# A change to a kernel

A Trainium2 kernel in raw Bass. Each change is traced through the code before it is run; then its result is given, and at the end why.

## The inputs

From the reference program:

~~~python
kernel_name = 'mk_adj_ffn_d2_adj_r2_7bce83'
~~~

The reference program's inputs, by name, type and shape:

~~~text
x: float32 [128, 64, 256]
adj: float32 [128, 64, 64]
nodemask: float32 [128, 64]
L0_gnn_Wqk: float32 [256, 512]
L0_gnn_Wv: float32 [256, 256]
L0_ffn_wg: float32 [256, 8]
L0_ffn_bg: float32 [8]
L0_ffn_w1: float32 [8, 256, 512]
L0_ffn_w3: float32 [8, 256, 512]
L0_ffn_w2: float32 [8, 512, 256]
L1_gnn_W1: float32 [256, 256]
L1_gnn_b1: float32 [256]
L1_gnn_W2: float32 [256, 256]
L1_gnn_b2: float32 [256]
L1_gnn_W3: float32 [256, 256]
L1_gnn_b3: float32 [256]
L1_ffn_Wg: float32 [256, 16]
L1_ffn_bg: float32 [16]
L1_ffn_We: float32 [16, 256, 256]
L1_ffn_be: float32 [16, 256]
~~~

## The kernel

This version passes the check below. Parts that the changes do not touch are left out, as marked.

~~~python
from contextlib import ExitStack
import concourse.bass as bass
# ... lines 3 to 8 stand in the diff
ACT = mybir.ActivationFunctionType
AX = mybir.AxisListType
P = 128
GRAPHS, NODES, D = 128, 64, 256
TOKENS = GRAPHS * NODES
TILES = TOKENS // P
GT = 4
GROUPS = TILES // GT
KD = D // P
E0, F0 = 8, 512
KF = F0 // P
E1 = 16
FG = 6
PART_T0 = (0, FG * GT)
PART_T = (FG * GT, TILES - FG * GT)
HT = max(PART_T)
MOST_PAD = E0 * (P - 1) // P
# ... lines 26 to 31 stand in the diff
ATT_SCALE = 1.0 / float(D) ** 0.5
CONST = {}
_at = 0
# ... lines 35 to 41 stand in the diff
def wait(eng, sem, value):
    if isinstance(value, int) and value <= 0:
        return
    eng.wait_ge(sem, value)
class At:
    def __init__(self, h, parity, shift=0):
        self.n = 2 * h + parity + shift
        self.slot = (parity + shift) % 2
        self.used = h + (parity + shift) // 2
def straight(first, last, body):
    for k in range(first, last):
        body(k // 2, k % 2)
def looped(eng, first, last, body):
    with eng.Fori(first // 2, last // 2, 1) as h:
        body(h, 0)
        body(h, 1)
def program(nc, x, adjT, maskT, wqkT, wv, wg0, bg0, w1, w3, w2, gw, gb, wg1, bg1, we, be, const, out):
    ctx = ExitStack()
    with ctx:
        def sb(name, shape, dt=F32):
            return ctx.enter_context(nc.sbuf_tensor(name, shape, dt))
        def sem(name):
            return ctx.enter_context(nc.semaphore(name))
        def dram(name, rows):
            return nc.dram_tensor(name, [rows, D], F32, kind="Internal").ap()
        x1_dram = dram("x1_dram", TOKENS)
# ... lines 68 to 75 stand in the diff
        wv_sb = sb("wv_sb", [P, KD, D])
# ... lines 77 to 79 left out
        gb_sb = sb("gb_sb", [P, 3, D])
# ... lines 81 to 99 stand in the diff
        tt = c(GT * 2 * D, "p (j a k n) -> p j a k n", j=GT, a=2, k=KD)
        v_sb = c(2 * GT * D, "p (s j n) -> p s j n", s=2, j=GT)
# ... lines 102 to 143 stand in the diff
        rstd1 = sb("rstd1", [P, GT])
# ... lines 145 to 171 left out
        n_end = sb("n_end", [P, E0])
        n_base = sb("n_base", [P, E0])
        tile_e = sb("tile_e", [1, max(PART_ITEMS), E0])
        tile_ef = sb("tile_ef", [1, max(PART_ITEMS)])
# ... lines 176 to 183 stand in the diff
        lg_e = sb("lg_e", [2 * GT, E1])
        lg_k = sb("lg_k", [2 * GT, E1])
# ... lines 186 to 188 left out
        expert = sb("expert", [P, 2, GT], I32)
        bank = [ctx.enter_context(nc.psum_tensor(f"bank{i}", [P, 512], F32)) for i in range(8)]
# ... lines 191 to 195 left out
        wqk_in = sem("wqk_in")
# ... lines 197 to 203 stand in the diff
        x1_out = [sem(f"x1_out{s}") for s in range(2)]
# ... lines 205 to 242 left out
        routed = sem("routed")
        xg_in = [sem(f"xg_in{s}") for s in range(2)]
        slots_copied = sem("slots_copied")
# ... lines 246 to 268 stand in the diff
        mv3_done = sem("mv3_done")
# ... lines 270 to 277 left out
        x3_done = sem("x3_done")
# ... lines 279 to 290 left out
        spread_mm = sem("spread_mm")
# ... lines 292 to 298 stand in the diff
        act_held = sem("act_held")
        dve_held = sem("dve_held")
        pool_held = sem("pool_held")
        EARLY, CONSTS = 3, 10
        SCATTER_FROM = 12
# ... lines 304 to 310 stand in the diff
            return t[ds(g * (GT * P), GT * P), :].rearrange("(j p) n -> p j n", p=P)
        @blk.sync
        def _(sp):
            def load(dst, src, done):
                sp.dma_start(dst, src).then_inc(done, 16)
# ... lines 316 to 330 left out
            def load_x(g):
                wait(sp, x_copied, g.n - 1)
                sp.sem_inc(sp_held, 1)
                wait(sp, xn_done, GT * (g.n - 1))
                sp.dma_start(xin[:, g.slot], tokens4(x, g.n)).then_inc(xin_in[g.slot], 16)
            def store_x1(g):
                sp.wait_ge(x1_done, g.n + 1)
                sp.dma_start(tokens4(x1_dram, g.n), x1[:, g.slot]).then_inc(x1_out[g.slot], 16)
# ... lines 339 to 355 stand in the diff
                        load_x(At(h, par, 2))
                    if prev:
                        store_x1(g0)
                        store_n1(g0)
                return body
# ... lines 361 to 368 left out
            ):
                load(dst, src, consts_in)
            for part, end in enumerate(PART_ITEMS):
                sp.dma_start(xs_dram[part][(end - MOST_PAD) * P:end * P, :].rearrange("(i p) n -> p i n", p=P),
# ... lines 373 to 380 stand in the diff
                wait(sp, xsT_mm, i.n - 1)
                sp.dma_start(xs[:, i.slot], xs_dram[part][ds((i.n - part * FI) * P, P), :]
                             ).then_inc(xs_in[i.slot], 16)
            def store_rows(i, part):
                sp.wait_ge(y_ready, i.n + 1)
                sp.dma_start(ys_dram[part][ds((i.n - part * FI) * P, P), :], y_sb[:, i.slot]
                             ).then_inc(ys_out[i.slot], 16)
            def stage_f(load_part, store_part):
                def body(h, par):
                    load_rows(At(h, par), load_part)
                    store_rows(At(h, par, -4), store_part)
                return body
            def part_scattered(groups, part):
                for s in range(2):
                    sp.wait_ge(scattered[s], (groups // 2) * GT * 2 * 16)
                sp.wait_ge(padded, (part + 1) * E0 * 16)
            for s in range(2):
                sp.wait_ge(x1_out[s], 16 * GROUPS // 2)
# ... lines 399 to 406 stand in the diff
            straight(0, 4, lambda h, par: load_rows(At(h, par), 0))
            straight(4, 6, stage_f(0, 0))
            looped(sp, 6, FI - 1, stage_f(0, 0))
            straight(FI - 1, FI, stage_f(0, 0))
            part_scattered(GROUPS, 1)
            straight(FI, FI + 4, stage_f(1, 0))
            straight(FI + 4, FI + 5, stage_f(1, 1))
# ... lines 414 to 427 stand in the diff
                        load_c(At(h, par, 1))
                        load_adj_c(At(h, par, 1))
                    if prev:
                        store_out(At(h, par, -1))
                return body
            straight(1, 4, stage_c(True, True))
# ... lines 434 to 441 stand in the diff
        def _(pool):
# ... lines 443 to 445 left out
            def rsqrt(g, mv, mv_sem, ve, ve_sem, rstd, rstd_sem):
                pool.wait_ge(mv_sem, g.n + 1)
                pool.tensor_tensor(ve[:, :], mv[:, :, 1], const_of("eps"), ALU.add).then_inc(ve_sem, 1)
                pool.wait_ge(ve_sem, g.n + 1)
                pool.tensor_tensor(rstd[:, :], ve[:, :], const_of("minus_half"), ALU.pow).then_inc(rstd_sem, 1)
            def load_for_scatter(q):
                wait(pool, scattered[q.slot], 2 * GT * 16 * q.used)
                pool.wait_ge(n1_out[q.slot], 16 * (q.used + 1))
# ... lines 454 to 459 left out
            def scatter(q, turn, part):
                if turn == 0:
                    copy_slots(q)
                    pool.wait_ge(slots_copied, q.n + 1)
                    pool.wait_ge(xg_in[q.slot], 16 * (q.used + 1))
                    pool.sem_inc(pool_held, 1)
                for j in SCATTER_TILES[turn]:
                    for c in range(2):
# ... lines 468 to 473 stand in the diff
                    pool.indirect_dma_start(xs_dram[part], IndirectOffsetOnAxis(ap=at, axis=0),
                                            zero[:, :], None).then_inc(padded, 16)
            def stage_a(nxt, prev, scat):
                def body(h, par):
                    if scat:
                        q = At(h - SCATTER_FROM // 2, par)
                        load_for_scatter(At(h - SCATTER_FROM // 2, par, 1)) if scat == 1 else None
                        scatter(q, 0, 0)
                    if nxt:
                        rsqrt(At(h, par, 1), mv1, mv1_done, ve1, ve1_done, rstd1, rstd1_done)
                    if scat:
                        scatter(q, 1, 0)
                    if prev:
                        rsqrt(At(h, par, -1), mv2, mv2_done, ve2, ve2_done, rstd2, rstd2_done)
                    if scat:
                        scatter(q, 2, 0)
# ... lines 490 to 497 stand in the diff
            pad(0)
            straight(SCATTER_FROM, GROUPS - 1, stage_a(True, True, 1))
# ... lines 500 to 502 left out
            pool.wait_ge(routed, 2)
            load_for_scatter(At(FG // 2, 0))
            pad(1)
            def second(more):
# ... lines 507 to 518 stand in the diff
                pool.sem_inc(pool_held, 1)
                copy_slots(g)
                pool.wait_ge(slots_copied, GROUPS + g.n + 1)
                pool.sem_inc(pool_held, 1)
                for j in range(GT):
                    for c in range(2):
                        at = slot_now[:, g.slot, 2 * j + c:2 * j + c + 1].bitcast(U32)
                        pool.indirect_dma_start(yg[:, g.slot, j, c], None, ys_dram[part],
# ... lines 527 to 536 stand in the diff
                rsqrt(g, mv1, mv3_done, ve1, ve3_done, rstd1, rstd3_done)
            def stage_c(nxt2, nxt, cur, prev, part=0):
                def body(h, par):
                    if nxt2:
                        gather_y(At(h, par, 2), part)
                    if nxt:
                        norm2(At(h, par, 1))
                    if prev:
                        gather_be(At(h, par, -1))
                    if cur:
                        rsqrt(At(h, par), mv2, mv4_done, ve2, ve4_done, rstd2, rstd4_done)
                return body
            for s in range(2):
                pool.wait_ge(ys_out[s], 16 * ((FI + 1 - s) // 2))
            for s in range(2):
# ... lines 552 to 560 stand in the diff
            for s in range(2):
                pool.wait_ge(ys_out[s], 16 * ITEMS // 2)
# ... lines 563 to 567 left out
        def _(act):
            act.wait_ge(early_in, 16 * EARLY)
            for b in range(2):
                act.wait_ge(mp_mm, b + 1)
                act.activation(mp[:, b], bank[b][:, 0:D], ACT.Copy).then_inc(mp_ready, 1)
# ... lines 573 to 609 left out
            def route_exps(part, k):
                act.wait_ge(route_exp, 6 * part + 2 * k + 1)
                act.activation(r_b[:, 0:PART_T[part], :], r_a[:, 0:PART_T[part], :], ACT.Exp
                               ).then_inc(route_exp, 1)
# ... lines 614 to 654 left out
# ... lines 655 to 660 stand in the diff
            def gelu(i):
# ... lines 662 to 683 stand in the diff
                               bank[pair][:, :], ACT.Copy).then_inc(a_ready[layer], 1)
# ... lines 685 to 688 left out
            def copy_n3T(g, pair):
# ... lines 690 to 692 left out
                for b in range(2):
                    ins = act.activation(
# ... lines 695 to 701 left out
            def stage_c(cur, prev):
                def body(h, par):
# ... lines 704 to 729 left out
        def _(pe):
# ... lines 731 to 785 left out
            def route_counts(part):
                pe.wait_ge(both_ready, part + 1)
                wait(pe, logit_ready, (ROUTE_STEPS[3] - 2, GROUPS)[part])
                n = PART_T[part] * E0
                a = both[:, 0:PART_T[part], :].rearrange("p t e -> p (t e)")
                pe.matmul(bank[7][:, 0:n], const_of("ones"), a, start=True, stop=True).then_inc(counts_mm, 1)
            def route_ranks(part):
                pe.wait_ge(counts_read, part + 1)
                n = PART_T[part] * E0
                a = both[:, 0:PART_T[part], :].rearrange("p t e -> p (t e)")
                pe.matmul(bank[7][:, 0:n], const_of("before"), a, start=True, stop=True).then_inc(ranks_mm, 1)
# ... lines 797 to 837 left out
# ... lines 838 to 862 stand in the diff
                for k in range(KF):
# ... lines 864 to 876 stand in the diff
                        h_transposes(At(h, par, -2))
                    if first:
                        rows_transposes(At(h, par))
                    if second:
                        up(At(h, par, -1))
                    if third:
                        down(At(h, par, -2))
# ... lines 884 to 898 stand in the diff
                for pair in range(2):
                    if layer == 0:
                        pe.wait_ge(n2_done, g.n + 1)
                        pe.wait_ge(adjc_in[g.slot], 32 * (g.used + 1))
                        src = n2[:, g.slot]
                        wait(pe, a_ready[2], 2 * (g.n - 1) + pair + 1)
                    else:
                        pe.wait_ge(relu_done[layer - 1], 2 * g.n + pair + 1)
                        src = hrelu
                        pe.wait_ge(a_ready[layer - 1], 2 * g.n + pair + 1)
                    for j in range(2):
                        for k in range(KD):
                            mm = pe.matmul(bank[pair][:, (j * KD + k) * P:(j * KD + k + 1) * P],
# ... lines 912 to 989 left out
        def _(dve):
# ... lines 991 to 1065 left out
            def step(ins):
                steps[0] += 1
                ins.then_inc(route_step, 1)
                dve.wait_ge(route_step, steps[0])
# ... lines 1070 to 1072 left out
            class Route:
                def __init__(self, part):
                    self.part, self.T, self.t0 = part, PART_T[part], PART_T0[part]
                    self.a, self.b, self.c, self.p, self.both = (
                        v[:, 0:self.T, :] for v in (r_a, r_b, r_c, r_p, both))
                    self.pick = [pick[:, c, 0:self.T, :] for c in range(2)]
                    self.k = r_k[:, 0:self.T]
# ... lines 1080 to 1149 left out
                def places(self):
                    n, items = self.T * E0, PART_ITEMS[self.part]
# ... lines 1152 to 1154 left out
                    dve.sem_inc(rank_read, 1)
# ... lines 1156 to 1161 left out
                    step(dve.tensor_tensor(tile_e[:, 0:items, :],
                                           const_of("tile_start", 1)[:, 0:items].unsqueeze(2)
# ... lines 1164 to 1171 stand in the diff
            def stage_a(nxt, cur, prev, route=None):
                def body(h, par):
# ... lines 1174 to 1212 left out
            straight(GROUPS, GROUPS + 1, stage_a(False, False, True))
# ... lines 1214 to 1230 stand in the diff
                ins.then_inc(x2_done, 1)
            def stats_x2(g):
                dve.wait_ge(x2_done, g.n + 1)
                norm_stats(g, x2[:, g.slot], st1, st3_done, mv1, mv3_done, n2_done)
            def norm_x2(g):
                dve.wait_ge(rstd3_done, g.n + 1)
                wait(dve, a_mm[0], 2 * (g.n - 1))
# ... lines 1238 to 1248 stand in the diff
                wait(dve, hsT_mm, i.n - 1)
# ... lines 1250 to 1262 stand in the diff
                        copy_y(At(h, par, -2))
# ... lines 1264 to 1279 stand in the diff
            def add_bias(g, layer):
                for pair in range(2):
# ... lines 1282 to 1285 left out
                    else:
                        wait(dve, x3_done, g.n)
# ... lines 1288 to 1299 left out
            def apply_x3(g):
                dve.wait_ge(rstd4_done, g.n + 1)
                wait(dve, n3T_mm, 2 * g.n)
                for j in range(GT):
                    ins = norm_rows(g, j, n3, x3[:, g.slot], mv2, rstd2)
# ... lines 1305 to 1313 left out
            def graph_gate(g):
# ... lines 1315 to 1333 left out
                dve.sem_inc(spread_done, 1)
            def take_gate(g):
                dve.wait_ge(spread_mm, g.n + 1)
                wait(dve, out_done, g.n - 1)
                wait(dve, beg_in[g.slot], GT * 16 * g.used)
                dve.tensor_copy(gate[:, g.slot], bank[4][:, E1:E1 + GT])
# ... lines 1340 to 1361 stand in the diff
                    if cur:
# ... lines 1363 to 1382 left out
                        apply_x3(g)
# ... lines 1384 to 1392 stand in the diff
            straight(GROUPS - 2, GROUPS - 1, stage_c(True, True, True))
            straight(GROUPS - 1, GROUPS, stage_c(False, True, True))
            straight(GROUPS, GROUPS + 1, stage_c(False, False, True))
def shape_constants():
# ... lines 1397 to 1399 left out
    def put(name, value):
        n, at = CONST[name]
        c[:, at:at + n] = value
# ... lines 1403 to 1406 left out
    put("own_tile", (i[:, None] // 2) == np.arange(GT)[None, :])
    put("rev0", E0 - np.arange(E0))
# ... lines 1409 to 1414 stand in the diff
    put("eps", EPS)
    put("minus_half", -0.5)
# ... lines 1417 to 1428 left out
        return nc.dram_tensor(name, a.shape, mybir.dt.from_np(a.dtype), kind="ExternalInput").ap()
# ... lines 1430 to 1438 left out
        w1=give("in_w1", L0_ffn_w1), w3=give("in_w3", L0_ffn_w3), w2=give("in_w2", L0_ffn_w2),
# ... lines 1440 to 1442 left out
        we=give("in_we", L1_ffn_We), be=give("in_be", L1_ffn_be),
# ... lines 1444 to 1449 left out
~~~

## The check

Each version is built for the chip and then run in the instruction-level simulator with its race detector on. The run must end, and the outputs must be finite and agree with the reference within bounds. A version can fail by a data race, a semaphore race, a deadlock, NaN or inf, wrong values, a read of memory that it has not written, or a refusal by the build. The simulator fills memory that was never written with NaN and refuses most reads of bytes that still belong to an earlier tile.

## Change 1, to the kernel above

~~~diff
--- before.py
+++ after.py
@@ -3,6 +3,7 @@
 from concourse import mybir
 from concourse.bass import IndirectOffsetOnAxis, ds
 F32 = mybir.dt.float32
+F32R = mybir.dt.float32r
 I32 = mybir.dt.int32
 U32 = mybir.dt.uint32
 ALU = mybir.AluOpType
@@ -26,6 +27,8 @@
 PART_ITEMS = tuple(2 * t + MOST_PAD for t in PART_T)
 FI = PART_ITEMS[0]
 ITEMS = sum(PART_ITEMS)
+WEIGHTS = 2 * KD * F0 + KF * D
+LOADS = 2 * E0
 SPARE = E0
 EPS = 1e-5
 JITTER2 = 2.0 * 0.01
@@ -35,7 +38,7 @@
 for _name, _n in (("ident", P), ("before", P), ("ones", P), ("half_of", P), ("own_tile", GT),
                   ("rev0", E0), ("rev1", E1), ("restart0", E0 * PART_T[0]),
                   ("restart1", E0 * PART_T[1]), ("tile_start", max(PART_ITEMS)), ("row", 1),
-                  ("spare0", SPARE), ("spare1", SPARE), ("eps", GT), ("minus_half", GT)):
+                  ("spare0", SPARE), ("spare1", SPARE), ("last0", E0), ("last1", E0), ("eps", GT), ("minus_half", GT)):
     CONST[_name] = (_n, _at)
     _at += _n
 CONST_COLS = _at
@@ -68,8 +71,13 @@
         n1_dram = dram("n1_dram", TOKENS)
         xs_dram = [dram(f"xs_dram{part}", (PART_ITEMS[part] + SPARE) * P) for part in range(2)]
         ys_dram = [dram(f"ys_dram{part}", PART_ITEMS[part] * P) for part in range(2)]
-        big = sb("big", [P, E0 * (2 * KD * F0 + KF * D)])
-        mid = sb("mid", [P, 14336])
+        work = sb("work", [P, 25600])
+        w_hi = sb("w_hi", [P, 2 * WEIGHTS], F32R)
+        w_lo = sb("w_lo", [P, 2 * WEIGHTS], F32R)
+        xsT_hi = sb("xsT_hi", [P, 2, KD * P], F32R)
+        xsT_lo = sb("xsT_lo", [P, 2, KD * P], F32R)
+        hsT_hi = sb("hsT_hi", [P, 2, F0], F32R)
+        hsT_lo = sb("hsT_lo", [P, 2, F0], F32R)
         cst = sb("cst", [P, CONST_COLS])
         mask = sb("mask", [P, TILES])
         mp = sb("mp", [P, KD, D])
@@ -81,19 +89,18 @@
         wg1_sb = sb("wg1_sb", [P, KD, E1])
         bg1_sb = sb("bg1_sb", [2 * GT, E1])
         zero = sb("zero", [P, D])
-        n2 = sb("n2", [P, 2, GT, D])
         def const_of(name, rows=P):
             n, at = CONST[name]
             return cst[0:rows, at:at + n]
         ident = const_of("ident")
         class Carve:
-            def __init__(self, buf):
-                self.buf, self.at = buf, 0
+            def __init__(self, at):
+                self.at = at
             def __call__(self, n, pattern=None, **sizes):
-                part = self.buf[:, self.at:self.at + n]
+                part = work[:, self.at:self.at + n]
                 self.at += n
                 return part.rearrange(pattern, **sizes) if pattern else part
-        c = Carve(mid)
+        c = Carve(0)
         adj_sb = c(2 * GT * P, "p (s j n) -> p s j n", s=2, j=GT)
         xin = c(2 * GT * D, "p (s j n) -> p s j n", s=2, j=GT)
         xn = c(2 * GT * D, "p (s j n) -> p s j n", s=2, j=GT)
@@ -102,42 +109,30 @@
         x1 = c(2 * GT * D, "p (s j n) -> p s j n", s=2, j=GT)
         n1 = c(2 * GT * D, "p (s j n) -> p s j n", s=2, j=GT)
         n1T = c(GT * D, "p (j k n) -> p j k n", j=GT, k=KD)
-        assert c.at <= 14336, c.at
+        stage_a_end = c.at
         wqk_stage = tt.rearrange("p j a k n -> p (j a k n)")[:, 0:4 * D]\
             .rearrange("p (h k n) -> p h k n", h=2, k=KD)
-        c = Carve(big)
-        w13_sb = [c(E0 * KD * F0) for _ in range(2)]
-        w2_sb = c(E0 * KF * D)
-        c = Carve(mid)
-        c(2 * GT * P)
-        x1c = c(2 * GT * D, "p (s j n) -> p s j n", s=2, j=GT)
+        c = Carve(2 * GT * P)
         yg = c(2 * GT * 2 * D, "p (s j c n) -> p s j c n", s=2, j=GT, c=2)
         x2 = c(2 * GT * D, "p (s j n) -> p s j n", s=2, j=GT)
-        c(2 * F0)
-        assert c.at == 9216 + 2 * F0
-        c(2 * F0)
+        n2 = c(2 * GT * D, "p (s j n) -> p s j n", s=2, j=GT)
+        under_f_end = c.at
         hT = c(GT * D, "p (j k n) -> p j k n", j=GT, k=KD)
         hsum = c(GT * D, "p (j n) -> p j n", j=GT)
-        assert c.at <= 14336, c.at
-        c = Carve(mid)
-        c(9216)
+        x3 = c(2 * GT * D, "p (s j n) -> p s j n", s=2, j=GT)
+        n3z = c(GT * KD * 2 * P, "p (j k g n) -> p j k g n", j=GT, k=KD, g=2)
+        we_at = c.at
+        we_sb = c(E1 * KD * D)
+        we_end = c.at
+        beg = c(GT * D, "p (j n) -> p j n", j=GT)
+        outc = c(GT * D, "p (j n) -> p j n", j=GT)
+        assert c.at <= 25600 and stage_a_end <= we_at - KD * F0
+        c = Carve(under_f_end)
         g_sb = c(2 * F0, "p (s n) -> p s n", s=2)
         h_sb = c(2 * F0, "p (s n) -> p s n", s=2)
-        hsT = c(2 * F0, "p (s k n) -> p s k n", s=2, k=KF)
+        xs = c(2 * D, "p (s n) -> p s n", s=2)
         y_sb = c(2 * D, "p (s n) -> p s n", s=2)
-        xs = c(2 * D, "p (s n) -> p s n", s=2)
-        xsT = c(2 * D, "p (s k n) -> p s k n", s=2, k=KD)
-        assert c.at <= 14336, c.at
-        c = Carve(big)
-        we_sb = c(E1 * KD * D)
-        hrelu = c(GT * D, "p (j n) -> p j n", j=GT)
-        x3 = c(2 * GT * D, "p (s j n) -> p s j n", s=2, j=GT)
-        n3 = c(GT * D, "p (j n) -> p j n", j=GT)
-        n3z = c(GT * KD * 2 * P, "p (j k g n) -> p j k g n", j=GT, k=KD, g=2)
-        beg = c(2 * GT * D, "p (s j n) -> p s j n", s=2, j=GT)
-        ysum = c(GT * D, "p (j n) -> p j n", j=GT)
-        outc = c(2 * GT * D, "p (s j n) -> p s j n", s=2, j=GT)
-        assert c.at <= 24576, c.at
+        w_raw = [Carve(at)(KD * F0) for at in (we_at - KD * F0, we_end, we_end + KD * F0)]
         st1 = sb("st1", [P, GT, 6])
         mv1 = sb("mv1", [P, GT, 2])
         ve1 = sb("ve1", [P, GT])
@@ -176,8 +171,13 @@
         pad_f = sb("pad_f", [P, E0])
         pad_ok = sb("pad_ok", [P, E0])
         pad_i = sb("pad_i", [P, 2, E0], I32)
-        expert_of = sb("expert_of", [1, ITEMS], I32)
+        tile_i = sb("tile_i", [1, max(PART_ITEMS)], I32)
+        load_of = sb("load_of", [1, ITEMS], I32)
+        ring_of = sb("ring_of", [1, ITEMS], I32)
+        used_at = sb("used_at", [1, LOADS], I32)
+        n_used = sb("n_used", [1, E0])
         xg = sb("xg", [P, 2, GT, D])
+        hrelu, n3 = xg[:, 0], xg[:, 1]
         slot_now = sb("slot_now", [P, 2, GT * 2], I32)
         m_T = sb("m_T", [P, KD, GT, 2])
         lg = sb("lg", [2 * GT, E1])
@@ -197,7 +197,10 @@
         zeroed = sem("zeroed")
         mp_mm = sem("mp_mm")
         mp_ready = sem("mp_ready")
-        experts_in = sem("experts_in")
+        raw_in = [sem(f"raw_in{w}") for w in range(3)]
+        hi_in = [sem(f"hi_in{w}") for w in range(3)]
+        lo_done = sem("lo_done")
+        w_ready = sem("w_ready")
         rows_zeroed = sem("rows_zeroed")
         xin_in = [sem(f"xin_in{s}") for s in range(2)]
         adj_in = [sem(f"adj_in{s}") for s in range(2)]
@@ -246,23 +249,25 @@
         scattered = [sem(f"scattered{s}") for s in range(2)]
         xs_in = [sem(f"xs_in{s}") for s in range(2)]
         xsT_mm = sem("xsT_mm")
+        xsT_hi_ready = sem("xsT_hi_ready")
         xsT_ready = sem("xsT_ready")
         w1_mm = sem("w1_mm")
         w3_mm = sem("w3_mm")
         gelu_done = sem("gelu_done")
         h_done = sem("h_done")
         hsT_mm = sem("hsT_mm")
+        hsT_hi_ready = sem("hsT_hi_ready")
         hsT_ready = sem("hsT_ready")
         y_mm = sem("y_mm")
         y_ready = sem("y_ready")
         ys_out = [sem(f"ys_out{s}") for s in range(2)]
         we_in = sem("we_in")
         n3z_zeroed = sem("n3z_zeroed")
-        x1c_in = [sem(f"x1c_in{s}") for s in range(2)]
+        x2_in = [sem(f"x2_in{s}") for s in range(2)]
         adjc_in = [sem(f"adjc_in{s}") for s in range(2)]
         yg_in = [sem(f"yg_in{s}") for s in range(2)]
         beg_in = [sem(f"beg_in{s}") for s in range(2)]
-        out_out = [sem(f"out_out{s}") for s in range(2)]
+        out_out = sem("out_out")
         half_sum = sem("half_sum")
         x2_done = sem("x2_done")
         st3_done = sem("st3_done")
@@ -292,7 +297,6 @@
         expert_ready = sem("expert_ready")
         out_mm = sem("out_mm")
         ysum_done = sem("ysum_done")
-        ygate_done = sem("ygate_done")
         out_done = sem("out_done")
         sp_held = sem("sp_held")
         pe_held = sem("pe_held")
@@ -304,7 +308,6 @@
         SCATTER_TILES = ((0,), (1, 2), (3,))
         ROUTE_STEPS = (8, 9, 10, 11)
         X2_AT = FI + 41
-        ROUTE_F_STEPS = (2, 3, 4, 5)
         GATE_STEPS, EXP_AFTER = 10, 3
         blk = ctx.enter_context(nc.Block())
         def tokens4(t, g):
@@ -339,17 +342,9 @@
             def store_n1(g):
                 sp.wait_ge(n1_done, g.n + 1)
                 sp.dma_start(tokens4(n1_dram, g.n), n1[:, g.slot]).then_inc(n1_out[g.slot], 16)
-            def load_expert(e):
-                for w_sb, w in ((w13_sb[0], w1), (w13_sb[1], w3), (w2_sb, w2)):
-                    n = KD * F0
-                    sp.dma_start(w_sb[:, ds(e * n, n)].rearrange("p (k n) -> p k n", n=w.shape[2]),
-                                 w[ds(e, 1), :, :].rearrange("e (k p) n -> p (e k) n", p=P)
-                                 ).then_inc(experts_in, 16)
-            def stage_a(nxt2, nxt, prev, expert=False):
+            def stage_a(nxt2, nxt, prev):
                 def body(h, par):
                     g1, g0 = At(h, par, 1), At(h, par, -1)
-                    if expert:
-                        load_expert(2 * h + par - 2)
                     if nxt:
                         load_adj(g1, adj_in, tt_mm, GT * (g1.n - 1))
                     if nxt2:
@@ -373,8 +368,7 @@
                              zero[:, :].unsqueeze(1).to_broadcast([P, MOST_PAD, D])).then_inc(rows_zeroed, 16)
             straight(0, 1, stage_a(True, True, False))
             straight(1, 2, stage_a(True, True, True))
-            looped(sp, 2, 2 + E0, stage_a(True, True, True, True))
-            looped(sp, 2 + E0, GROUPS - 2, stage_a(True, True, True))
+            looped(sp, 2, GROUPS - 2, stage_a(True, True, True))
             straight(GROUPS - 2, GROUPS - 1, stage_a(False, True, True))
             straight(GROUPS - 1, GROUPS + 1, stage_a(False, False, True))
             def load_rows(i, part):
@@ -399,8 +393,8 @@
                 sp.wait_ge(n1_out[s], 16 * GROUPS // 2)
             sp.wait_ge(n1T_mm, 2 * GROUPS)
             def load_c(g):
-                wait(sp, x2_done, g.n - 1)
-                sp.dma_start(x1c[:, g.slot], tokens4(x1_dram, g.n)).then_inc(x1c_in[g.slot], 16)
+                wait(sp, x3_done, g.n - 1)
+                sp.dma_start(x2[:, g.slot], tokens4(x1_dram, g.n)).then_inc(x2_in[g.slot], 16)
             def load_adj_c(g):
                 load_adj(g, adjc_in, a_mm[2], 2 * (g.n - 1))
             part_scattered(FG, 0)
@@ -414,14 +408,13 @@
             for par in range(2):
                 load_c(At(0, par))
                 load_adj_c(At(0, par))
+            sp.dma_start(we_sb.rearrange("p (e k n) -> p e k n", e=E1, k=KD),
+                         we.rearrange("e (k p) n -> p e k n", p=P)).then_inc(we_in, 16)
             looped(sp, FI + 5, ITEMS, stage_f(1, 1))
             straight(ITEMS, ITEMS + 4, lambda h, par: store_rows(At(h, par, -4), 1))
-            sp.wait_ge(y_mm, ITEMS)
-            sp.dma_start(we_sb.rearrange("p (e k n) -> p e k n", e=E1, k=KD),
-                         we.rearrange("e (k p) n -> p e k n", p=P)).then_inc(we_in, 16)
             def store_out(g):
                 sp.wait_ge(out_done, g.n + 1)
-                sp.dma_start(tokens4(out, g.n), outc[:, g.slot]).then_inc(out_out[g.slot], 16)
+                sp.dma_start(tokens4(out, g.n), outc).then_inc(out_out, 16)
             def stage_c(nxt, prev):
                 def body(h, par):
                     if nxt:
@@ -434,8 +427,8 @@
             looped(sp, 4, GROUPS - 2, stage_c(True, True))
             straight(GROUPS - 2, GROUPS - 1, stage_c(True, True))
             straight(GROUPS - 1, GROUPS + 1, stage_c(False, True))
+            sp.wait_ge(out_out, 16 * GROUPS)
             for s in range(2):
-                sp.wait_ge(out_out[s], 16 * GROUPS // 2)
                 sp.wait_ge(n1_out[s], 16 * GROUPS // 2)
                 sp.wait_ge(ys_out[s], 16 * ITEMS // 2)
         @blk.gpsimd
@@ -468,6 +461,38 @@
                         at = slot_now[:, q.slot, 2 * j + c:2 * j + c + 1].bitcast(U32)
                         pool.indirect_dma_start(xs_dram[part], IndirectOffsetOnAxis(ap=at, axis=0),
                                                 xg[:, q.slot, j], None).then_inc(scattered[q.slot], 16)
+            def matrix(w, e):
+                src = (w1, w3, w2)[w]
+                return src[ds(e, 1), :, :].rearrange("e (k p) n -> p (e k) n", p=P)
+            def as_rows(part, w):
+                return part.rearrange("p (k n) -> p k n", n=(F0, F0, D)[w])
+            def load_raw(e):
+                for w in range(3):
+                    pool.dma_start(as_rows(w_raw[w], w), matrix(w, e)).then_inc(raw_in[w], 16)
+            def in_ring(t, w, slot):
+                at = slot * WEIGHTS + w * KD * F0
+                return t[:, at:at + KD * F0]
+            def load_hi(e, slot):
+                for w in range(3):
+                    pool.dma_start(as_rows(in_ring(w_hi, w, slot), w), matrix(w, e)).then_inc(hi_in[w], 16)
+            def split(q, slot, w):
+                pool.wait_ge(raw_in[w], 16 * (q + 1))
+                pool.wait_ge(hi_in[w], 16 * (q + 1))
+                pool.sem_inc(pool_held, 1)
+                pool.tensor_tensor(in_ring(w_lo, w, slot), w_raw[w], in_ring(w_hi, w, slot).bitcast(F32),
+                                   ALU.subtract).then_inc(lo_done, 1)
+                if w == 2:
+                    pool.wait_ge(lo_done, 3 * (q + 1))
+                    pool.sem_inc(w_ready, 1)
+            def prepare(q, e, slot, more=True):
+                used = pool.value_load(used_at[0:1, ds(q - 2, 1)], min_val=1, max_val=ITEMS + 1)
+                pool.wait_ge(y_mm, used)
+                pool.sem_inc(pool_held, 1)
+                load_hi(e, slot)
+                for w in range(3):
+                    split(q, slot, w)
+                if more:
+                    load_raw(e + 1 if isinstance(e, int) and e < E0 - 1 else 0 if isinstance(e, int) else e + 1)
             def pad(part):
                 for e in range(E0):
                     at = pad_i[:, part, e:e + 1].bitcast(U32)
@@ -490,8 +515,15 @@
                 return body
             straight(-1, 0, stage_a(True, False, 0))
             straight(0, 1, stage_a(True, False, 0))
-            straight(1, 4, stage_a(True, True, 0))
-            looped(pool, 4, SCATTER_FROM, stage_a(True, True, 0))
+            for e in range(2):
+                load_raw(e)
+                load_hi(e, e)
+                for w in range(3):
+                    straight(1 + 3 * e + w, 2 + 3 * e + w, stage_a(True, True, 0))
+                    split(e, e, w)
+            load_raw(2)
+            straight(7, 8, stage_a(True, True, 0))
+            looped(pool, 8, SCATTER_FROM, stage_a(True, True, 0))
             pool.wait_ge(routed, 1)
             pool.wait_ge(rows_zeroed, 2 * 16)
             load_for_scatter(At(0, 0))
@@ -507,12 +539,18 @@
                 def body(h, par):
                     if more:
                         load_for_scatter(At(h, par, 1))
-                    for third in range(3):
-                        scatter(At(h, par), third, 1)
+                    for turn in range(3):
+                        scatter(At(h, par), turn, 1)
                 return body
-            looped(pool, FG, GROUPS - 2, second(True))
-            straight(GROUPS - 2, GROUPS - 1, second(True))
-            straight(GROUPS - 1, GROUPS, second(False))
+            for q in range(2, 2 + (GROUPS - FG) // 2):
+                g = FG + 2 * (q - 2)
+                straight(g, g + 1, second(True))
+                straight(g + 1, g + 2, second(g + 2 < GROUPS))
+                prepare(q, q, q % 2)
+            for q in range(2 + (GROUPS - FG) // 2, E0):
+                prepare(q, q, q % 2)
+            for q in (E0, E0 + 1):
+                prepare(q, q - E0, q % 2)
             def gather_y(g, part):
                 wait(pool, x2_done, g.n - 1)
                 pool.wait_ge(slots_copied, GROUPS + g.n)
@@ -527,10 +565,10 @@
                                                 IndirectOffsetOnAxis(ap=at, axis=0)).then_inc(yg_in[g.slot], 16)
             def gather_be(g):
                 pool.wait_ge(expert_ready, g.n + 1)
-                wait(pool, out_done, g.n - 1)
+                wait(pool, out_done, g.n)
                 pool.sem_inc(pool_held, 1)
                 for j in range(GT):
-                    pool.indirect_dma_start(beg[:, g.slot, j], None, be,
+                    pool.indirect_dma_start(beg[:, j], None, be,
                                             IndirectOffsetOnAxis(ap=expert[:, g.slot, j:j + 1].bitcast(U32),
                                                                  axis=0)).then_inc(beg_in[g.slot], 16)
             def norm2(g):
@@ -552,9 +590,14 @@
                 pool.wait_ge(scattered[s], 2 * GT * 16 * GROUPS // 2)
             for par in range(2):
                 gather_y(At(0, par), 0)
+            with pool.Fori(E0 // 2 + 1, E0 - 1, 1) as h:
+                prepare(2 * h, 2 * h - E0, 0)
+                prepare(2 * h + 1, 2 * h + 1 - E0, 1)
+            prepare(LOADS - 2, E0 - 2, 0)
+            prepare(LOADS - 1, E0 - 1, 1, more=False)
+            pool.wait_ge(w_ready, LOADS)
+            pool.memset(n3z.rearrange("p j k g n -> p (j k g n)"), 0.0).then_inc(n3z_zeroed, 1)
             norm2(At(0, 0))
-            pool.wait_ge(y_mm, ITEMS)
-            pool.memset(n3z.rearrange("p j k g n -> p (j k g n)"), 0.0).then_inc(n3z_zeroed, 1)
             straight(0, 1, stage_c(True, True, True, False))
             straight(1, 4, stage_c(True, True, True, True))
             assert FG == 4 + 2
@@ -655,6 +698,8 @@
             straight(GROUPS - 1, GROUPS, stage_a(False, True, True, True))
             straight(GROUPS, GROUPS + 1, stage_a(False, False, True, True))
             straight(GROUPS + 1, GROUPS + 2, stage_a(False, False, False, True))
+            for k in range(3):
+                route_exps(1, k)
             for s in range(2):
                 act.wait_ge(x1_out[s], 16 * GROUPS // 2)
                 act.wait_ge(n1_out[s], 16 * GROUPS // 2)
@@ -662,22 +707,31 @@
                 act.wait_ge(w1_mm, i.n + 1)
                 wait(act, h_done, i.n - 1)
                 act.activation(g_sb[:, i.slot], bank[2 + i.slot][:, :], ACT.Gelu).then_inc(gelu_done, 1)
-            def copy_hsT(i):
+            def hi_h(i):
                 act.wait_ge(hsT_mm, i.n + 1)
-                wait(act, y_mm, i.n - 1)
-                act.activation(hsT[:, i.slot].rearrange("p k n -> p (k n)"), bank[0][:, :], ACT.Copy
-                               ).then_inc(hsT_ready, 1)
-            def stage_f(h, par):
-                copy_hsT(At(h, par, -2))
-                gelu(At(h, par, -1))
-            straight(1, 2, lambda h, par: gelu(At(h, par, -1)))
-            for k in range(2, 6):
-                straight(k, k + 1, stage_f)
-                if k in ROUTE_F_STEPS[0:3]:
-                    route_exps(1, ROUTE_F_STEPS.index(k))
-            looped(act, 6, ITEMS, stage_f)
-            straight(ITEMS, ITEMS + 1, stage_f)
-            straight(ITEMS + 1, ITEMS + 2, lambda h, par: copy_hsT(At(h, par, -2)))
+                wait(act, y_mm, i.n)
+                act.activation(hsT_hi[:, i.slot], bank[0][:, :], ACT.Copy).then_inc(hsT_hi_ready, 1)
+            def hi_x(i):
+                act.wait_ge(xsT_mm, i.n + 1)
+                wait(act, w3_mm, i.n - 1)
+                act.activation(xsT_hi[:, i.slot], bank[1][:, 0:D], ACT.Copy).then_inc(xsT_hi_ready, 1)
+            def stage_f(first, second, third):
+                def body(h, par):
+                    if third:
+                        hi_h(At(h, par, -2))
+                    if first:
+                        hi_x(At(h, par))
+                    if second:
+                        gelu(At(h, par, -1))
+                return body
+            straight(0, 1, stage_f(True, False, False))
+            straight(1, 2, stage_f(True, True, False))
+            straight(2, 4, stage_f(True, True, True))
+            looped(act, 4, ITEMS, stage_f(True, True, True))
+            straight(ITEMS, ITEMS + 1, stage_f(False, True, True))
+            straight(ITEMS + 1, ITEMS + 2, stage_f(False, False, True))
+            for s in range(2):
+                act.wait_ge(scattered[s], 2 * GT * 16 * GROUPS // 2)
             def copy_a(g, layer, pair):
                 act.wait_ge(a_mm[layer], 2 * g.n + pair + 1)
                 act.activation(hT[:, 2 * pair:2 * pair + 2].rearrange("p j k n -> p (j k n)"),
@@ -838,25 +892,33 @@
             straight(GROUPS - 1, GROUPS, stage_a(False, True, True, True))
             straight(GROUPS, GROUPS + 1, stage_a(False, False, True, True))
             straight(GROUPS + 1, GROUPS + 2, stage_a(False, False, False, True))
-            pe.wait_ge(experts_in, 3 * E0 * 16)
-            pe.wait_ge(routed, 1)
+            route_counts(1)
+            route_ranks(1)
+            pe.wait_ge(routed, 2)
+            pe.sem_inc(y_mm, 1)
             def rows_transposes(i):
                 pe.wait_ge(xs_in[i.slot], 16 * (i.used + 1))
                 wait(pe, xsT_ready, i.n)
                 for k in range(KD):
                     mm = pe.transpose(bank[1][:, k * P:(k + 1) * P], xs[:, i.slot, k * P:(k + 1) * P], ident)
                 mm.then_inc(xsT_mm, 1)
+            def three_passes(to, hi, lo, w_columns, depth):
+                n = to.shape[1]
+                for a, w in ((hi, w_hi), (hi, w_lo), (lo, w_hi)):
+                    for k in range(depth):
+                        mm = pe.matmul(to, a[:, k * P:(k + 1) * P], w[:, ds(w_columns + k * n, n)],
+                                       start=(a is hi and w is w_hi and k == 0),
+                                       stop=(a is lo and k == depth - 1))
+                return mm
             def up(i):
-                e = pe.value_load(expert_of[0:1, ds(i.n, 1)], min_val=0, max_val=E0 - 1)
+                load = pe.value_load(load_of[0:1, ds(i.n, 1)], min_val=1, max_val=LOADS)
+                ring = pe.value_load(ring_of[0:1, ds(i.n, 1)], min_val=0, max_val=1)
+                pe.wait_ge(w_ready, load)
                 pe.wait_ge(xsT_ready, i.n + 1)
                 wait(pe, h_done, i.n - 1)
                 for w, done in ((0, w1_mm), (1, w3_mm)):
-                    for k in range(KD):
-                        mm = pe.matmul(bank[2 + 2 * w + i.slot][:, :], xsT[:, i.slot, k],
-                                       w13_sb[w][:, ds(e * (KD * F0) + k * F0, F0)],
-                                       start=(k == 0), stop=(k == KD - 1))
-                    mm.then_inc(done, 1)
-                return e
+                    three_passes(bank[2 + 2 * w + i.slot][:, :], xsT_hi[:, i.slot], xsT_lo[:, i.slot],
+                                 ring * WEIGHTS + w * KD * F0, KD).then_inc(done, 1)
             def h_transposes(i):
                 pe.wait_ge(h_done, i.n + 1)
                 wait(pe, hsT_ready, i.n)
@@ -864,13 +926,11 @@
                     mm = pe.transpose(bank[0][:, k * P:(k + 1) * P], h_sb[:, i.slot, k * P:(k + 1) * P], ident)
                 mm.then_inc(hsT_mm, 1)
             def down(i):
-                e = pe.value_load(expert_of[0:1, ds(i.n, 1)], min_val=0, max_val=E0 - 1)
+                ring = pe.value_load(ring_of[0:1, ds(i.n, 1)], min_val=0, max_val=1)
                 pe.wait_ge(hsT_ready, i.n + 1)
                 wait(pe, y_ready, i.n)
-                for k in range(KF):
-                    mm = pe.matmul(bank[6][:, 0:D], hsT[:, i.slot, k],
-                                   w2_sb[:, ds(e * (KF * D) + k * D, D)], start=(k == 0), stop=(k == KF - 1))
-                mm.then_inc(y_mm, 1)
+                three_passes(bank[6][:, 0:D], hsT_hi[:, i.slot], hsT_lo[:, i.slot],
+                             ring * WEIGHTS + 2 * KD * F0, KF).then_inc(y_mm, 1)
             def stage_f(first, second, third):
                 def body(h, par):
                     if third:
@@ -884,15 +944,8 @@
                 return body
             straight(0, 1, stage_f(True, False, False))
             straight(1, 2, stage_f(True, True, False))
-            straight(2, 5, stage_f(True, True, True))
-            straight(5, 6, stage_f(True, True, True))
-            route_counts(1)
-            straight(6, 7, stage_f(True, True, True))
-            route_ranks(1)
-            straight(7, 8, stage_f(True, True, True))
-            looped(pe, 8, FI - 1 - 20, stage_f(True, True, True))
-            pe.wait_ge(routed, 2)
-            looped(pe, FI - 1 - 20, ITEMS, stage_f(True, True, True))
+            straight(2, 4, stage_f(True, True, True))
+            looped(pe, 4, ITEMS, stage_f(True, True, True))
             straight(ITEMS, ITEMS + 1, stage_f(False, True, True))
             straight(ITEMS + 1, ITEMS + 2, stage_f(False, False, True))
             def times_adj(g, layer):
@@ -1164,8 +1217,15 @@
                                            .to_broadcast([1, items, E0]),
                                            n_end[0:1, :].unsqueeze(1).to_broadcast([1, items, E0]), ALU.is_ge))
                     step(dve.tensor_reduce(tile_ef[:, 0:items], tile_e[:, 0:items, :], AX.X, ALU.add))
-                    dve.tensor_scalar(expert_of[:, self.part * FI:self.part * FI + items], tile_ef[:, 0:items],
-                                      float(E0 - 1), None, ALU.min).then_inc(routed, 1)
+                    at = self.part * FI
+                    step(dve.tensor_scalar(load_of[:, at:at + items], tile_ef[:, 0:items], float(E0 - 1),
+                                           float(self.part * E0 + 1), ALU.min, ALU.add))
+                    step(dve.tensor_scalar(tile_i[:, 0:items], tile_ef[:, 0:items], float(E0 - 1), None, ALU.min))
+                    step(dve.tensor_scalar(ring_of[:, at:at + items], tile_i[:, 0:items], 1, None,
+                                           ALU.bitwise_and))
+                    step(dve.tensor_scalar(n_used[:, :], n_end[0:1, :], 1.0 / P, float(at + 1), ALU.mult, ALU.add))
+                    dve.tensor_tensor(used_at[:, self.part * E0:(self.part + 1) * E0], n_used[:, :],
+                                      const_of(f"last{self.part}", 1), ALU.max).then_inc(routed, 1)
                 def piece(self, k):
                     (self.scores, lambda: self.choice(0), lambda: self.choice(1), self.counts, self.places)[k]()
             route0, route1 = Route(0), Route(1)
@@ -1214,17 +1274,17 @@
             for s in range(2):
                 dve.wait_ge(x1_out[s], 16 * GROUPS // 2)
                 dve.wait_ge(n1_out[s], 16 * GROUPS // 2)
-            dve.wait_ge(routed, 1)
+            for k in range(5):
+                route1.piece(k)
             def add_x2(g):
-                dve.wait_ge(x1c_in[g.slot], 16 * (g.used + 1))
+                dve.wait_ge(x2_in[g.slot], 16 * (g.used + 1))
                 dve.wait_ge(yg_in[g.slot], 2 * GT * 16 * (g.used + 1))
-                wait(dve, x3_done, g.n - 1)
                 for c in range(2):
                     for j in range(GT):
                         ins = dve.scalar_tensor_tensor(
                             out=x2[:, g.slot, j], in0=yg[:, g.slot, j, c],
                             scalar=weight[:, ds(g.n * GT + j, 1), c],
-                            in1=(x1c if c == 0 else x2)[:, g.slot, j], op0=ALU.mult, op1=ALU.add)
+                            in1=x2[:, g.slot, j], op0=ALU.mult, op1=ALU.add)
                     if c == 0:
                         ins.then_inc(half_sum, 1)
                         dve.wait_ge(half_sum, g.n + 1)
@@ -1238,11 +1298,14 @@
                 for j in range(GT):
                     ins = norm_rows(g, j, n2[:, g.slot], x2[:, g.slot], mv1, rstd1)
                 ins.then_inc(n2_done, 1)
-            def copy_xsT(i):
-                dve.wait_ge(xsT_mm, i.n + 1)
-                wait(dve, w3_mm, i.n - 1)
-                dve.tensor_copy(xsT[:, i.slot].rearrange("p k n -> p (k n)"), bank[1][:, 0:D]
-                                ).then_inc(xsT_ready, 1)
+            def lo_x(i):
+                dve.wait_ge(xsT_hi_ready, i.n + 1)
+                dve.tensor_tensor(xsT_lo[:, i.slot], bank[1][:, 0:D], xsT_hi[:, i.slot].bitcast(F32),
+                                  ALU.subtract).then_inc(xsT_ready, 1)
+            def lo_h(i):
+                dve.wait_ge(hsT_hi_ready, i.n + 1)
+                dve.tensor_tensor(hsT_lo[:, i.slot], bank[0][:, :], hsT_hi[:, i.slot].bitcast(F32),
+                                  ALU.subtract).then_inc(hsT_ready, 1)
             def mul_h(i):
                 dve.wait_ge(gelu_done, i.n + 1)
                 dve.wait_ge(w3_mm, i.n + 1)
@@ -1250,13 +1313,15 @@
                 dve.tensor_tensor(h_sb[:, i.slot], bank[4 + i.slot][:, :], g_sb[:, i.slot], ALU.mult
                                   ).then_inc(h_done, 1)
             def copy_y(i):
-                dve.wait_ge(y_mm, i.n + 1)
+                dve.wait_ge(y_mm, i.n + 2)
                 wait(dve, ys_out[i.slot], 16 * i.used)
                 dve.tensor_copy(y_sb[:, i.slot], bank[6][:, 0:D]).then_inc(y_ready, 1)
             def stage_f(first, second, third):
                 def body(h, par):
+                    if third:
+                        lo_h(At(h, par, -2))
                     if first:
-                        copy_xsT(At(h, par))
+                        lo_x(At(h, par))
                     if second:
                         mul_h(At(h, par, -1))
                     if third:
@@ -1264,16 +1329,10 @@
                 return body
             straight(0, 1, stage_f(True, False, False))
             straight(1, 2, stage_f(True, True, False))
-            for k in range(2, 8):
-                straight(k, k + 1, stage_f(True, True, True))
-                if k in ROUTE_F_STEPS:
-                    route1.piece(ROUTE_F_STEPS.index(k))
-                elif k == ROUTE_F_STEPS[-1] + 1:
-                    route1.piece(4)
+            straight(2, 8, stage_f(True, True, True))
             looped(dve, 8, X2_AT, stage_f(True, True, True))
             add_x2(At(0, 0))
             stats_x2(At(0, 0))
-            norm_x2(At(0, 0))
             looped(dve, X2_AT, ITEMS, stage_f(True, True, True))
             straight(ITEMS, ITEMS + 1, stage_f(False, True, True))
             straight(ITEMS + 1, ITEMS + 2, stage_f(False, False, True))
@@ -1340,22 +1399,19 @@
                 dve.tensor_copy(expert[:, g.slot], bank[4][:, E1 + GT:E1 + 2 * GT]).then_inc(expert_ready, 1)
             def finish(g):
                 dve.wait_ge(beg_in[g.slot], GT * 16 * (g.used + 1))
-                wait(dve, ygate_done, g.n)
+                wait(dve, out_out, 16 * g.n)
                 for pair in range(2):
                     dve.wait_ge(out_mm, 2 * g.n + pair + 1)
-                    dve.tensor_tensor(ysum[:, 2 * pair:2 * pair + 2].rearrange("p j n -> p (j n)"),
+                    dve.tensor_tensor(outc[:, 2 * pair:2 * pair + 2].rearrange("p j n -> p (j n)"),
                                       bank[6 + pair][:, :],
-                                      beg[:, g.slot, 2 * pair:2 * pair + 2].rearrange("p j n -> p (j n)"),
+                                      beg[:, 2 * pair:2 * pair + 2].rearrange("p j n -> p (j n)"),
                                       ALU.add).then_inc(ysum_done, 1)
                 dve.wait_ge(ysum_done, 2 * g.n + 2)
-                wait(dve, out_out[g.slot], 16 * g.used)
                 for j in range(GT):
-                    ins = dve.scalar_tensor_tensor(out=outc[:, g.slot, j], in0=ysum[:, j],
+                    ins = dve.scalar_tensor_tensor(out=outc[:, j], in0=outc[:, j],
                                                    scalar=gate[:, g.slot, j:j + 1], in1=x3[:, g.slot, j],
                                                    op0=ALU.mult, op1=ALU.add)
                 ins.then_inc(out_done, 1)
-                dve.wait_ge(out_done, g.n + 1)
-                dve.sem_inc(ygate_done, 1)
             def stage_c(nxt, cur, prev):
                 def body(h, par):
                     g1, g, gp = (At(h, par, d) for d in (1, 0, -1))
@@ -1384,9 +1440,11 @@
                     if prev:
                         finish(gp)
                 return body
-            dve.wait_ge(y_mm, ITEMS)
+            norm_x2(At(0, 0))
+            dve.wait_ge(w_ready, LOADS)
             for s in range(2):
                 dve.wait_ge(ys_out[s], 16 * ITEMS // 2)
+                dve.wait_ge(scattered[s], 2 * GT * 16 * GROUPS // 2)
             straight(0, 1, stage_c(True, True, False))
             straight(1, 4, stage_c(True, True, True))
             looped(dve, 4, GROUPS - 2, stage_c(True, True, True))
@@ -1409,6 +1467,7 @@
     put("rev1", E1 - np.arange(E1))
     for part in range(2):
         put(f"restart{part}", np.arange(E0 * PART_T[part]) % PART_T[part] != 0)
+        put(f"last{part}", (np.arange(E0) == E0 - 1) * (1 + sum(PART_ITEMS[0:part + 1])))
         put(f"spare{part}", P * (PART_ITEMS[part] + np.arange(SPARE))[None, :] + i[:, None])
     put("tile_start", P * np.arange(max(PART_ITEMS)))
     put("row", i[:, None])
~~~

### Trace

1. The diff, in order.
   - Constants: `F32R`, `WEIGHTS` = 3072, `LOADS` = 16, `last0/last1`.
   - Buffers: one `work` [P,25600] replaces `big`, `mid` and `n2`; float32r rings `w_hi`, `w_lo`; `xsT_hi/lo`, `hsT_hi/lo`; `hrelu`, `n3` become `xg` halves.
   - Index rows: `load_of`, `ring_of`, `used_at` replace `expert_of`.
   - Semaphores: `raw_in`, `hi_in`, `lo_done`, `w_ready`, the two hi-ready ones, `x2_in`, a single `out_out`.
   - SP: expert loads removed, `x2` loaded directly, `we_sb` loaded earlier.
   - Pool: `load_raw`, `load_hi`, `split`, `prepare`; `n3z` memset moved.
   - ACT: `hi_h`, `hi_x`. PE: three passes, part 1 routing moved ahead. DVE: `lo_x`, `lo_h`, route pieces moved, single `outc`.

2. Layout. FI = 55, ITEMS = 142. Stage A: adj 0–1024, xin to 3072, xn to 5120, tt to 7168, v to 9216, x1 to 11264, n1 to 13312, n1T to 14336. Later view: yg 1024–5120, x2 to 7168, n2 to 9216, hT to 10240, hsum to 11264, x3 to 13312, n3z to 15360, we to 23552, beg to 24576, outc to 25600. F view: g 9216, h 10240, xs 11264, y 11776–12288. `w_raw` sits at 14336, 23552 and 24576. The assertion reads 14336 <= 14336 and holds. Large buffers were 96+56+8 = 160 KiB; they are 100+48+12 = 160 KiB. Only about a KiB of small rows is added; the full total cannot be formed.

3. Do early raw loads hit stage A? They start at 14336, where n1T ends. `we_sb` at 15360–23552 touches no `w_raw`, so dropping SP's `y_mm` wait before it is harmless. `x2` loads land on old `tt`; SP has passed `sp.wait_ge(n1T_mm, 2 * GROUPS)`, after every `tt` use for those groups. xs over n1 follows the `n1_out` waits, and g over x1 follows ACT's `x1_out` waits.

4. Legality of float32r. `load_hi` copies float32 DRAM to a float32r ring from the Pool queue; the Trainium skill says such a destination always casts and that casts need GpSimd's software descriptors. `w_lo` is a Pool subtraction entirely in SBUF, and `xsT_hi` comes from ACT reading PSUM. Both matmul operands carry float32r. Outputs are 512 or 256 fp32 columns, within one bank. `start` is true only on the first of the three passes and `stop` only on the last.

5. Ring contents. Slot offset is `slot*3072 + w*1024`; PE uses `ring*WEIGHTS + w*KD*F0` for w1/w3 and `2*KD*F0` for w2, with rows stepped by 512 or 256. These match `as_rows`. `load_of` is min(e,7)+8*part+1, from 1 to 16; `ring_of` is e&1, equal to q%2 because 8 is even.

6. Loading trips. e=0: three DMAs each on raw and hi, splits wait 16, `lo_done` reaches 3, then `w_ready` 1. e=1 takes it to 2. `prepare(2,2,0)` reads `used_at[0]`, waits `y_mm`, then reloads slot 0. `prepare(7)` has e=7 and preloads 0; `prepare(8,0)` consumes it. The Fori has h=5,6, giving q=10..13 with e=2..5; `prepare(13)` preloads 6, q=14 preloads 7, q=15 has `more=False`. Each raw reload follows `pool.wait_ge(lo_done, 3 * (q + 1))`, so it cannot overwrite an unread raw matrix, and each semaphore has one DMA in flight.

7. Is the reuse threshold right? `y_mm` starts with an extra 1, so `used = n_end/128 + part*55 + 1` means every item of that load is down. Tail items past `n_end` clamp to expert 7; `last` gives 56 and 143, covering them. Maximum 143 equals the declared `ITEMS + 1`. `copy_y` accordingly waits i+2, and `hi_h` waits y_mm >= i, meaning item i-2 is finished.

8. Can PE block on a load which waits on PE? At stage i+1, `up(i)` precedes `down(i-1)`. If i opens load l, then `prepare(l)` waits for the last item of load l-2. With load l-1 holding at least one tile, that item is at most i-2, whose `down` ran at stage i. Only an expert with zero tiles in a part would make the cycle; parts carry 6144 and 10240 assignments over 8 experts, averaging 768 and 1280. The gate inputs are not printed, so this is a small residual risk rather than a shown fault.

9. Can Pool's `prepare` starve SP? SP stops at item 55 for all part 1 scatters. Those come before `prepare(6)`, needing only experts 0–3 of part 0 finished. SP has loaded through item 54 and stored through 50 by then, so the cycle does not form with ordinary expert sizes.

10. F pipeline. At stage k PE runs h_transposes(k-2), rows(k), up(k-1), down(k-2); ACT hi_h(k-2), hi_x(k), gelu(k-1); DVE lo_h(k-2), lo_x(k), mul_h(k-1), copy_y(k-2). `hi_x(k)` needs `w3_mm` k-1, supplied at PE stage k-1. Bank 1 is read by ACT, then by DVE after `xsT_hi_ready`, and rewritten only after `xsT_ready`. Bank 0 follows the same chain through `hsT_ready`. Neither chain has overlapping engines, which the PSUM collision rule would punish.

11. Routing of part 1. DVE runs five pieces before F, ACT runs its three exponentials first, and PE runs counts and ranks on bank 7, then waits `routed` 2. The final `used_at` increment follows stepped writes of `load_of` and `ring_of`, so PE's and Pool's register loads read finished bytes.

12. Transition to C. Pool's gather of groups 0 and 1 precedes `prepare(10)`, so DVE's `add_x2` at item 96 is fed. `norm_x2(0)` moves after F, so PE cannot start C, nor ACT overwrite g with hT, before all `mul_h`. The `n3z` memset follows `w_ready` 16, when raw reads are complete. DVE waits `w_ready`, `ys_out` and `scattered` before x3, beg, outc and n3; ACT also waits `scattered` before its C work.

13. C buffers. `load_c(g)` waits x3_done >= g-1; at stage 1 it loads 2 after group 0's x3. In-place `x2` is re-read only after `half_sum`. `gather_be(g)` waits out_done >= g, supplied by finish(g-1) one stage earlier. `finish(g)` waits `out_out` 16*g, and store g needs its own `out_done`, so only one store is in flight. The removed `out_done` wait in `finish` guarded the old `ysum`; `outc` is now guarded by `out_out`, while the adds before scaling are joined by `ysum_done`. The x3 wait lines are partly left out.

14. No failure follows from the printed lines. The riskiest access is `load_hi` overwriting a ring slot which PE may still read; `pool.wait_ge(y_mm, used)` closes it. The forecast is a pass, with leftover risk in an empty expert or an unseen build limit.

Verdict before the run: it passes the check (chance of passing: 77 in 100).

### Result

The version passed the check.

## Why change 1 passed

A near version deadlocked:

~~~text
DeadlockException: Deadlock detected!
simulate(): machine quiescent with 17 timeline(s) still parked — deadlock:
  core 0 I-1479: parked on SemWait { wait: SyncWait { sync_type: semaphore, id: 181, ant_name: Some("y_mm"), wait_mode: sem_ge_reg, wait_value: None, wait_reg: Some("Pool_tmp_load_used_at_1463") }, receive_overhead_ns: 8 }
  core 0 I-2828: parked on SemWait { wait: SyncWait { sync_type: semaphore, id: 178, ant_name: Some("hsT_mm"), wait_mode: sem_ge_reg, wait_value: None, wait_reg: Some("Activation_tmp_2810") }, receive_overhead_ns: 4 }
[cut]
~~~

From that version to this one:

~~~diff
--- before.py
+++ after.py
@@ -550,11 +550,6 @@
             for q in range(2 + (GROUPS - FG) // 2, E0):
                 prepare(q, q, q % 2)
-            with pool.Fori(E0 // 2, E0 - 1, 1) as h:
-                prepare(2 * h, 2 * h - E0, 0)
-                prepare(2 * h + 1, 2 * h + 1 - E0, 1)
-            prepare(LOADS - 2, E0 - 2, 0)
-            prepare(LOADS - 1, E0 - 1, 1, more=False)
-            pool.wait_ge(w_ready, LOADS)
-            pool.memset(n3z.rearrange("p j k g n -> p (j k g n)"), 0.0).then_inc(n3z_zeroed, 1)
+            for q in (E0, E0 + 1):
+                prepare(q, q - E0, q % 2)
             def gather_y(g, part):
                 wait(pool, x2_done, g.n - 1)
@@ -596,4 +591,11 @@
             for par in range(2):
                 gather_y(At(0, par), 0)
+            with pool.Fori(E0 // 2 + 1, E0 - 1, 1) as h:
+                prepare(2 * h, 2 * h - E0, 0)
+                prepare(2 * h + 1, 2 * h + 1 - E0, 1)
+            prepare(LOADS - 2, E0 - 2, 0)
+            prepare(LOADS - 1, E0 - 1, 1, more=False)
+            pool.wait_ge(w_ready, LOADS)
+            pool.memset(n3z.rearrange("p j k g n -> p (j k g n)"), 0.0).then_inc(n3z_zeroed, 1)
             norm2(At(0, 0))
             straight(0, 1, stage_c(True, True, True, False))
@@ -1332,5 +1334,4 @@
             add_x2(At(0, 0))
             stats_x2(At(0, 0))
-            norm_x2(At(0, 0))
             looped(dve, X2_AT, ITEMS, stage_f(True, True, True))
             straight(ITEMS, ITEMS + 1, stage_f(False, True, True))
@@ -1440,4 +1441,5 @@
                         finish(gp)
                 return body
+            norm_x2(At(0, 0))
             dve.wait_ge(w_ready, LOADS)
             for s in range(2):
~~~

The place most likely to break is Pool's program order. At `X2_AT` = 96, DVE runs `add_x2(At(0, 0))`, which waits on `yg_in`; only Pool's `gather_y` raises it. In the near version all remaining `prepare` calls stood before `gather_y`, and each stops at `pool.wait_ge(y_mm, used)`. With DVE held there, `lo_h(93)` is its last, so PE holds at `down(94)` and `y_mm` stops at 95. The message shows Pool parked on `y_mm` with a register loaded from `used_at`, and Activation on `hsT_mm`, as that cycle would leave them. Which load it was is not named; likely one of the later part 1 experts.

Here, of those calls, only the two of `for q in (E0, E0 + 1):` precede the gather. q=8 must: `down(54)` follows `up(55)`, which needs load 9, and the gather needs item 54 stored. q=9 waits for at most 56, which PE reaches. The other six loads follow `gather_y(At(0, par), 0)`.

`norm_x2(At(0, 0))` had to move too. It waits on `rstd3_done` from Pool's `norm2(At(0, 0))`, which in both versions stands after the last `prepare`; left at step 96 it would close the same cycle (not run). The deciding rule comes from the code: in-order engines with a circular wait.

On a chip. No chip run of this version is shown, and a pass in the simulator leaves that open.

The trace in hindsight. The forecast was right. Step 12 decided it: "Pool's gather of groups 0 and 1 precedes `prepare(10)`, so DVE's `add_x2` at item 96 is fed." It closes the gather half of the near version's cycle. Step 12 explains the `norm_x2` move only by buffer reuse and does not follow its wait on `rstd3_done`, the other half; step 14 names the `load_hi` overwrite as the riskiest access instead of this order. The pass settles, for these inputs in the simulator, the doubts about an empty expert (step 8), Pool starving SP (step 9) and an unseen build limit (step 14). The x3 waits of step 13 rested partly on left-out lines.

To carry over. When weight loads paced by a consumer's counter share an in-order queue with gathers that feed the same pipeline, find how far the counter can rise before each gather is needed, and check that no earlier wait on that queue asks for more. Check too each early consumer wait whose producer moved behind those loads.
